# A change to a kernel

A Trainium2 kernel in raw Bass. Each change is traced through the code before it is run; then its result is given, and at the end why.

## The inputs

From the reference program:

~~~python
kernel_name = 'mk_gnn_resnorm_d4_gnn_r16_b4ee9a'
~~~

The reference program's inputs, by name, type and shape:

~~~text
x: float32 [6250, 128]
src: int32 [200000]
dst: int32 [200000]
edge_attr_3: float32 [200000, 3]
edge_weight1: float32 [200000, 1]
L0_gnn_t_emb: float32 [128]
L0_gnn_g1: float32 [128]
L0_gnn_bn1: float32 [128]
L0_gnn_W1: float32 [128, 128]
L0_gnn_b1: float32 [128]
L0_gnn_Wt1: float32 [128, 128]
L0_gnn_bt1: float32 [128]
L0_gnn_g2: float32 [128]
L0_gnn_bn2: float32 [128]
L0_gnn_W2: float32 [128, 128]
L0_gnn_b2: float32 [128]
L0_gnn_Wt2: float32 [128, 128]
L0_gnn_bt2: float32 [128]
L1_gnn_W: float32 [128, 128]
L1_gnn_att_src: float32 [4, 32]
L1_gnn_att_dst: float32 [4, 32]
L1_gnn_bias: float32 [128]
L2_gnn_Wq: float32 [128, 128]
L2_gnn_bq: float32 [128]
L2_gnn_Wk: float32 [128, 128]
L2_gnn_bk: float32 [128]
L2_gnn_Wv: float32 [128, 128]
L2_gnn_bv: float32 [128]
L2_gnn_We1: float32 [128, 1]
L2_gnn_be1: float32 [128]
L2_gnn_We2: float32 [8, 128]
L2_gnn_be2: float32 [8]
L2_gnn_Wo: float32 [128, 128]
L2_gnn_bo: float32 [128]
L2_gnn_ln_g: float32 [128]
L2_gnn_ln_b: float32 [128]
L3_gnn_W_msg: float32 [256, 128]
L3_gnn_b_msg: float32 [128]
L3_gnn_W_upd: float32 [256, 128]
L3_gnn_b_upd: float32 [128]
~~~

## The kernel

This version passes the check below. Parts that the changes do not touch are left out, as marked.

~~~python
import itertools
import math
from contextlib import ExitStack
import concourse.bass as bass
from concourse import mybir
F32 = mybir.dt.float32
BF16 = mybir.dt.bfloat16
I32 = mybir.dt.int32
ALU = mybir.AluOpType
ACT = mybir.ActivationFunctionType
AX = mybir.AxisListType
P = 128
N = 6250
C = 128
# ... lines 15 to 19 left out
BC = 7
NCH = NB // BC
# ... lines 22 to 27 left out
H1, D1 = 4, 32
H2, D2 = 8, 16
A1 = C + H1
# ... lines 31 to 47 left out
SIDE = 8
# ... lines 49 to 60 left out
assert NB % BC == 0 and 0 < LAST <= EC and EC % (2 * BODY) == 0 and T % P == 0
# ... lines 62 to 73 left out
class Link:
    def __init__(self, sem):
        self.sem, self.base, self.n, self.turn, self.per = sem, 0, 0, 0, 0
    def loop(self, turn, per):
        self.base += self.n
        self.turn, self.per, self.n = turn, per, 0
    def end(self, turns):
        assert self.n == self.per, (self.n, self.per)
        self.base += turns * self.per
        self.turn, self.per, self.n = 0, 0, 0
# ... lines 84 to 89 left out
def allocate(nc, ctx, a, out):
# ... lines 91 to 101 left out
    k.sem = phase_sem
# ... lines 103 to 109 left out
    k.tab_a_dram = dram("tab_a", (NP, H1))
# ... lines 111 to 118 left out
    k.ident = sb("ident", [P, P])
# ... lines 120 to 137 left out
    k.nodev = sb("nodev", [P, NB, 2 * H1])
    k.asrc = sb("asrc", [P, NB, H1])
    k.wide = k.acc[:, 0:BODY * 2 * C].rearrange("p (m c) -> p m c", c=2 * C)
    k.maxa = sb("maxa", [P, NB * H1])
# ... lines 142 to 147 left out
    room = sb("room", [P, sum(sizes)])
    ends = [sum(sizes[:m + 1]) for m in range(4)]
    k.gat = room[:, 0:ends[0]].rearrange("p (m c) -> p m c", c=A2)
    k.oneh = room[:, ends[0]:ends[1]].rearrange("p (m c) -> p m c", c=P)
    k.hot_t = room[:, ends[1]:ends[2]].rearrange("p (m c) -> p m c", c=G * P)
    k.wk = room[:, ends[2]:ends[3]]
    k.chunk_room = room
    k.tmp = sb("tmp", [P, 256])
    k.offs = sb("offs", [P, NB1])
    k.st = sb("st", [P, BC, 16])
    k.psum_pair = [ctx.enter_context(nc.psum_tensor(f"banks{i}", [P, 1024], F32))[:, :] for i in range(4)]
    k.psum = [k.psum_pair[i // 2][:, i % 2 * 512:(i % 2 + 1) * 512] for i in range(8)]
# ... lines 160 to 184 left out
    k.cell_src = room[:, 0:Q // 2].bitcast(BF16)
    spots = [room[:, Q // 2 + m * HOT:Q // 2 + (m + 1) * HOT] for m in range(3)]
# ... lines 187 to 196 left out
    k.message_strips = k.strips[2:4] + [room[:, 0:HALF_NP]]
# ... lines 198 to 208 left out
def load_phase(nc, k):
# ... lines 210 to 212 left out
    link = Link(k.sem("const_step"))
    pattern = k.h[:, :, :].rearrange("p b c -> p (b c)")
    with nc.Block() as block:
        @block.sync
        def _(sp):
# ... lines 218 to 223 left out
            def load_rows(dst, src, lo, up):
                load(dst[lo:up, :], src[lo * EC:up * EC].rearrange("(p c) -> p c", c=EC))
# ... lines 226 to 247 left out
        def _(act):
            act.wait_ge(filled, 2)
            half = TD // 2
            rows = k.by_src_dram.rearrange("(p s r) f -> p s (r f)", p=P, s=2)
            for s in range(2):
                act.dma_start(rows[:, s, :], pattern[:, 0:half * 4]).then_inc(zero_done, 16)
            rows = k.by_dst_dram.rearrange("(p s r) f -> p s (r f)", p=P, s=2)
            for s in range(2):
                act.dma_start(rows[:, s, :], pattern[:, half * 4:half * 6]).then_inc(zero_done, 16)
            act.wait_ge(zero_done, 64)
        @block.gpsimd
        def _(pool):
            pool.iota(k.ramp_i[:, :], pattern=[[1, P]], base=0, channel_multiplier=0).then_inc(iotas, 1)
            pool.iota(k.idx[:, 0:NG], pattern=[[1, NG]], base=0, channel_multiplier=0).then_inc(iotas, 1)
            pool.iota(k.row_i[:, :], pattern=[[1, 1]], base=0, channel_multiplier=1).then_inc(iotas, 1)
        @block.vector
        def _(dve):
            half = TD // 2
            dve.memset(k.raw_s[96:EP, :], NP).then_inc(padded, 1)
            dve.memset(k.raw_d[96:EP, :], NP).then_inc(padded, 1)
            dve.memset(k.w_f[96:EP, :], 0.0).then_inc(padded, 1)
            link(dve, dve.memset(pattern[:, 0:half * 6], 0.0))
            p4 = pattern[:, 0:half * 4].rearrange("p (r f) -> p r f", f=4)
            p2 = pattern[:, half * 4:half * 6].rearrange("p (r f) -> p r f", f=2)
            dve.memset(p4[:, :, 1:2], PAD).then_inc(filled, 1)
            dve.memset(p2[:, :, 1:2], PAD).then_inc(filled, 1)
            dve.memset(k.ones[:, :], 1.0)
            dve.wait_ge(iotas, 3)
            dve.tensor_copy(k.loc[:, 0:NG], k.idx[:, 0:NG])
            link(dve, dve.tensor_copy(k.ramp[:, :], k.ramp_i[:, :]))
            link(dve, dve.tensor_copy(k.row[:, :], k.row_i[:, :]))
            dve.tensor_scalar(k.ident[:, :], k.ramp[:, :], k.row[:, 0:1], None, ALU.is_equal)
            dve.tensor_scalar(k.ident_bf[:, :], k.ramp[:, :], k.row[:, 0:1], None, ALU.is_equal)
            dve.tensor_scalar(k.lower[:, :], k.ramp[:, :], k.row[:, 0:1], None, ALU.is_lt)
            dve.tensor_copy(k.ramp_pair[:, :, 0], k.ramp[:, :])
            dve.tensor_copy(k.ramp_pair[:, :, 1], k.ramp[:, :])
            dve.tensor_scalar(k.below[:, :], k.ramp[:, :], k.row[:, 0:1], None, ALU.is_gt)
            dve.tensor_scalar(k.upto[:, :], k.ramp[:, :], k.row[:, 0:1], None, ALU.is_ge).then_inc(k.const, 1)
def fields_phase(nc, k):
    link = Link(k.sem("field_step"))
    with nc.Block() as block:
        @block.vector
        def _(dve):
            dve.tensor_copy(k.src_rec[:, :, 2], k.w_f)
            dve.memset(k.src_rec[:, :, 3], 0.0)
            link(dve, dve.tensor_scalar(k.shifted, k.raw_d, 7, None, ALU.arith_shift_right))
            dve.tensor_copy(k.dhi_bf, k.shifted)
            link(dve, dve.tensor_copy(k.dhi, k.shifted))
            link(dve, dve.tensor_scalar(k.shifted, k.raw_d, P - 1, None, ALU.bitwise_and))
            dve.tensor_copy(k.dlo_bf, k.shifted)
            link(dve, dve.tensor_scalar(k.mask, k.dhi, float(NB), PAD, ALU.is_ge, ALU.mult))
            link(dve, dve.tensor_tensor(k.dst_rec[:, :, 1], k.shifted, k.mask, ALU.add))
            dve.tensor_scalar(k.src_rec[:, :, 0], k.raw_d, float(NP - 1), None, ALU.min)
            dve.tensor_scalar(k.dst_rec[:, :, 0], k.raw_s, float(NP - 1), None, ALU.min)
            link(dve, dve.tensor_scalar(k.shifted, k.raw_s, 7, None, ALU.arith_shift_right))
            link(dve, dve.tensor_copy(k.shi_bf, k.shifted))
            link(dve, dve.tensor_scalar(k.shifted, k.raw_s, P - 1, None, ALU.bitwise_and))
            link(dve, dve.tensor_scalar(k.mask, k.shi_bf, float(NB), PAD, ALU.is_ge, ALU.mult))
            dve.tensor_tensor(k.src_rec[:, :, 1], k.shifted, k.mask, ALU.add)
            dve.tensor_scalar(k.shi64_bf, k.shi_bf, 64.0, None, ALU.mult)
            dve.scalar_tensor_tensor(k.cell_key, k.shi_bf, 64.0, k.dhi, ALU.mult, ALU.add)
# ... lines 309 to 317 left out
def count_phase(nc, k):
    made, taken, zeroed, summed, drained, turned, rounded, ended, compared, tabled = (k.sem("count_" + n) for n in (
        "made", "taken", "zeroed", "summed", "drained", "turned", "rounded", "ended", "compared", "tabled"))
    tallied, dst_summed, dst_rounded, dst_compared, dst_tabled = (k.sem("count_" + n) for n in (
        "tallied", "dst_summed", "dst_rounded", "dst_compared", "dst_tabled"))
    link = Link(k.sem("count_step"))
# ... lines 324 to 335 left out
    end, total = k.st[0:NB, 0, 3:4], k.st[0:NB1, 0, 4:5]
# ... lines 337 to 340 left out
    groups_i, groups = k.tmp[0:NB1, 64:64 + NB1].bitcast(I32), k.tmp[0:NB1, 128:128 + NB1]
    before, shift = k.tmp[0:NB1, 192:192 + NB1], k.cell_shift[0:NB1, :]
    count, base = k.cell_count[0:NB1, :], k.cell_base[0:NB1, :]
    with nc.Block() as block:
        @block.vector
        def _(dve):
# ... lines 347 to 357 left out
            with dve.Fori(1, TURNS // 2) as i:
# ... lines 359 to 361 left out
            dve.wait_ge(turned, 1)
            dve.tensor_copy(k.deg[:, :], degrees[:, 0:NB])
            link(dve, dve.tensor_copy(count, cells))
            dve.sem_inc(tallied, 1)
# ... lines 366 to 378 left out
            link(dve, dve.tensor_tensor_scan(before, groups, k.zeros[0:NB1, 0:NB1], 0.0, ALU.add, ALU.add))
            link(dve, dve.tensor_tensor(before, before, groups, ALU.subtract))
            link(dve, dve.scalar_tensor_tensor(shift, before, float(GE), sums[0:NB1, 64:64 + NB1], ALU.mult, ALU.add))
            dve.wait_ge(ended, 1)
            link(dve, dve.tensor_scalar(first, prefix[0:NB1, 0:1], float(GE), None, ALU.mult))
            link(dve, dve.tensor_copy(end, prefix[0:NB, 1:2]))
            link(dve, dve.tensor_scalar(base, base, first, None, ALU.add))
            dve.tensor_tensor(shift, shift, base, ALU.subtract)
            dve.tensor_scalar(past, k.loc[0:NB, 0:NG], end, None, ALU.is_ge).then_inc(compared, 1)
            link(dve, dve.tensor_copy(dst_end, prefix[0:NB, 2:3]))
            dve.tensor_scalar(dst_past, k.loc[0:NB, 0:NG], dst_end, None, ALU.is_ge).then_inc(dst_compared, 1)
            for which, done, bank in (("src", tabled, 4), ("dst", dst_tabled, 6)):
# ... lines 391 to 393 left out
                dve.tensor_scalar(table[0:1, 0:512], k.psum[bank][0:1, 0:512], float(NB - 1), None, ALU.min)
                dve.tensor_scalar(table[0:1, 512:NG], k.psum[bank + 1][0:1, 0:NG - 512], float(NB - 1), None, ALU.min)
        @block.tensor
        def _(pe):
            pe.wait_ge(zeroed, 1)
            pe.matmul(counts, none[:, 0:NB1], none[:, 0:BOTH], start=True, stop=False, skip_group_check=True)
            with pe.Fori(0, TURNS // 2) as i:
# ... lines 401 to 409 left out
            pe.transpose(cells, by_to[:, 0:NB1], k.ident[0:NB1, 0:NB1])
            pe.transpose(degrees, by_to[:, NB1:BOTH], k.ident[0:NB1, 0:NB1]).then_inc(turned, 1)
# ... lines 412 to 430 left out
class Stream:
    def __init__(self, k):
        self.k = k
        self.made, self.turned, self.turn_copied, self.spread, self.ranked, self.added, self.table_copied, \
            self.looked, self.picked, self.slotted = (k.sem("stream_" + n) for n in (
                "made", "turned", "turn_copied", "spread", "ranked", "added", "table_copied", "looked", "picked",
                "slotted"))
        self.link = Link(k.sem("stream_step"))
        self.shifted = k.sem("stream_shifted")
        size = NB1 * 8
        room = k.chunk_room
        hots = [room[:, m * size:(m + 1) * size].bitcast(BF16).rearrange("p (o c i) -> p o c i", o=8, i=2)
                for m in range(4)]
        self.hot_s, self.hot_d = hots[0:2], hots[2:4]
        room = room[:, 4 * size:]
        self.turn_sb = [room[0:NB1, m * 512:(m + 1) * 512] for m in range(2)]
        room = room[:, 1024:]
        self.tables = [room[0:NB1, m * P:m * P + 2 * NB1] for m in range(4)]
        room = room[:, 4 * P:]
        self.matches = [room[:, m * P:(m + 1) * P] for m in range(4)]
        room = room[:, 4 * P:]
        self.chosen = [room[:, m * 64:m * 64 + NB1] for m in range(8)]
        room = room[:, 8 * 64:]
        take = lambda m: room[:, m * 32:(m + 1) * 32].rearrange("p (s t) -> p s t", s=2)
# ... lines 455 to 462 left out
    def vector(self, dve):
        k, link = self.k, self.link
# ... lines 465 to 468 left out
        def body(i, r, first, last, count=None):
# ... lines 470 to 506 left out
        with dve.Fori(1, TURNS // 2 - 1) as i:
            link.loop(i - 1, 10)
            body(i * 2, 0, False, False)
            body(i * 2 + 1, 1, False, False)
        link.end(TURNS // 2 - 2)
        body(TURNS - 2, 0, False, False)
        body(TURNS - 1, 1, False, True)
    def tensor(self, pe):
        k = self.k
        pe.matmul(self.table, k.ident[0:NB1, 0:NB1], k.cell_base[0:NB1, :], start=True, stop=False,
                  skip_group_check=True).then_inc(self.added, 1)
        def turn(i, r, g, first):
# ... lines 519 to 523 left out
            last.then_inc(self.turned, 1)
# ... lines 525 to 559 left out
        with pe.Fori(1, TURNS // 2 - 1) as i:
# ... lines 561 to 564 left out
    def scalar(self, act):
        k = self.k
        def copy_turn(i, g, first):
            act.wait_ge(self.turned, i * 4 + g + 1)
# ... lines 569 to 583 left out
        with act.Fori(1, TURNS - 1) as i:
            body(i, False, False)
        body(TURNS - 1, False, True)
class Incidence:
    def __init__(self, nc, k):
        self.nc, self.k = nc, k
        self.spanned, self.placed, self.split, self.chosen, self.used, self.addressed, self.numbered = (
            k.sem("incidence_" + n) for n in ("spanned", "placed", "split", "chosen", "used", "addressed", "numbered"))
        self.link = Link(k.sem("incidence_step"))
# ... lines 593 to 609 left out
        self.number, self.valid, self.last, self.value, self.first, self.apart = (
            acc[:, m * 32:m * 32 + QJ] for m in range(6))
        acc = acc[:, 192:]
        self.low, self.up, self.scale, self.spare_i, self.spare, self.spare_1, self.back, self.sign, self.stride, \
            self.start, self.sixteenth, self.place = (acc[:, m:m + 1] for m in range(12))
        self.place_i = acc[:, 12:13].bitcast(I32)
        self.low, self.up, self.scale = self.low[0:NB, :], self.up[0:NB, :], self.scale[0:NB, :]
        self.spare_i = self.spare_i.bitcast(I32)
    def vector(self, dve):
        k, link = self.k, self.link
# ... lines 620 to 641 left out
        link(dve, dve.tensor_copy(self.up, table[:, 0, NB - 1:NB]))
        dve.wait_ge(self.numbered, 2)
        link(dve, dve.tensor_copy(self.of_row, self.of_row.bitcast(I32)))
        for m in range(8):
            numbers = self.of_row[:, m * QC:(m + 1) * QC]
            link(dve, dve.tensor_scalar(self.past, numbers, self.up, None, ALU.is_ge))
# ... lines 648 to 660 left out
        dve.sem_inc(self.split, 1)
        for b, (j, n) in enumerate(self.loads):
# ... lines 663 to 672 left out
            dve.sem_inc(self.used, 1)
# ... lines 674 to 698 left out
    def tensor(self, pe):
# ... lines 700 to 704 left out
        for b, (j, n) in enumerate(self.loads):
            if b >= 8:
                pe.wait_ge(self.used, b - 7)
# ... lines 708 to 724 left out
class Scatter:
# ... lines 726 to 732 left out
    def gpsimd(self, pool, lo, up, slotted=None, extra=None):
        for t in range(lo, up):
            if slotted and t % ROUND_COLUMNS == 0:
                pool.wait_ge(slotted, t // ROUND_COLUMNS + 1)
            if extra and t == lo + 4 * ROUND_COLUMNS:
                extra(pool)
            turn, r = divmod((t - lo) // HALF, self.SETS)
            if (t - lo) % HALF == 0 and turn:
# ... lines 741 to 744 left out
        for r in range(self.SETS):
            pool.wait_ge(self.scattered[r], ((up - lo) // HALF - r + self.SETS - 1) // self.SETS * HALF * 16)
def rank_phase(nc, k):
    turned = k.sem("we2_turned")
    scatter, head, stream, incidence = Scatter(k, "src"), Scatter(k, "dst"), Stream(k), Incidence(nc, k)
    with nc.Block() as block:
        @block.gpsimd
        def _(pool):
            incidence.gpsimd(pool)
            scatter.gpsimd(pool, 0, EC, slotted=stream.slotted)
            head.gpsimd(pool, 0, HEAD)
        @block.sync
        def _(sp):
            incidence.sync(sp)
        @block.scalar
        def _(act):
            stream.scalar(act)
        @block.tensor
        def _(pe):
            pe.transpose(k.psum[7][:, 0:H2], k.we2[:, :], k.ident[0:H2, 0:H2]).then_inc(turned, 1)
            stream.tensor(pe)
            pe.wait_ge(stream.slotted, TURNS)
            incidence.tensor(pe)
        @block.vector
        def _(dve):
            dve.wait_ge(turned, 1)
            dve.tensor_copy(k.we2t[:, :], k.psum[7][:, 0:H2])
            stream.vector(dve)
            incidence.vector(dve)
def second_scatter_phase(nc, k):
    scatter = Scatter(k, "dst")
    loaded, turned, copied, rowed, halved, sined, taken = (k.sem("cut_" + s) for s in (
        "loaded", "turned", "copied", "rowed", "halved", "sined", "taken"))
# ... lines 778 to 784 left out
    link = Link(k.sem("cut_step"))
# ... lines 786 to 795 left out
    both = T // (2 * SIDE)
    def store(eng, c, j, s):
        _, places = nc.values_load_multi_w_load_instructions(
            k.addr_row[c][:, bass.ds(j * SUB + s * SIDE, SIDE)],
            engines=[(mybir.EngineType.SP, mybir.EngineType.Activation)[c]], min_val=0, max_val=NB * NP + 31,
            skip_runtime_bounds_check_because="cell addresses are made from block numbers below NB")
        for m, place in enumerate(places):
# ... lines 803 to 805 left out
    with nc.Block() as block:
        @block.gpsimd
        def _(pool):
            def cell_rows(pool):
                pool.wait_ge(rowed, 32 * (T // P))
                for j in range(QJ):
                    pool.indirect_dma_start(
                        k.cell_rows[:, j, :], None, k.inc_rows_dram,
                        bass.IndirectOffsetOnAxis(k.inc_col[:, j:j + 1], axis=0)).then_inc(gathered, 16)
            scatter.gpsimd(pool, HEAD, EC, extra=cell_rows)
        @block.sync
        def _(sp):
            sp.dma_start(rec, k.by_src_dram.rearrange("(p t) f -> p t f", p=P)[:, 0:T, :]).then_inc(loaded, 16)
            for m in range(T // P):
                sp.wait_ge(copied, m + 1)
# ... lines 821 to 838 left out
            with sp.Fori(0, both - 1) as j:
# ... lines 840 to 843 left out
            with sp.Fori(both - 1, CELL_TURNS) as j:
# ... lines 845 to 856 left out
        def _(pe):
            pe.wait_ge(loaded, 16)
            for m in range(T // P):
                if m >= 2:
                    pe.wait_ge(copied, m - 1)
                for u, f in enumerate((0, 1, 2)):
                    last = pe.transpose(k.psum[m % 2][:, u * P:(u + 1) * P], rec[:, m * P:(m + 1) * P, f], k.ident[:, :])
                last.then_inc(turned, 1)
            pe.wait_ge(copied, T // P)
            for b, (j, n) in enumerate(rounds):
# ... lines 867 to 869 left out
                for u in range(n):
                    last = pe.matmul(flag[:, u * P:(u + 1) * P],
                                     k.inc_flag[:, j + u:j + u + 1].to_broadcast([P, P]), k.ident[:, :],
                                     start=True, stop=True)
                if j + n == QJ:
                    last = pe.matmul(flag[:, n * P:(n + 1) * P],
                                     k.inc_flag[:, QJ:QJ + 1].to_broadcast([P, P]), k.ident[:, :],
# ... lines 877 to 880 left out
                for u in range(n):
                    pe.matmul(to[:, u * P:(u + 1) * P], k.cell_rows[:, j + u, 0:P], k.ident[:, :], start=True, stop=False)
                    last = pe.matmul(to[:, u * P:(u + 1) * P], k.inc_neg[:, j + u:j + u + 1].to_broadcast([P, P]),
                                     k.ident[:, :], start=False, stop=True)
                last.then_inc(mapped, 1)
                for u in range(n):
                    last = pe.matmul(frm[:, u * P:(u + 1) * P], k.cell_rows[:, j + u, P:2 * P], k.ident[:, :],
# ... lines 888 to 916 left out
            with pe.Fori(1, both) as j:
                body(j, False, True)
            with pe.Fori(both, CELL_TURNS) as j:
                body(j, False, False)
        @block.scalar
        def _(act):
# ... lines 923 to 925 left out
            for b, (j, n) in enumerate(rounds):
                for m, out in enumerate((k.cell_flag, k.cell_dst, k.cell_src)):
# ... lines 928 to 942 left out
            def body(j, first, units, kept_units):
                for s in range(2):
# ... lines 945 to 947 left out
                    before = (j, 0) if s else (j - 1, 1)
                    if first and not s:
                        continue
                    if kept_units[s]:
                        for b in range(U):
                            keep_bias(before[0], before[1] * U + b)
                    store(act, 1, *before)
            act.wait_ge(addressed, 48)
            body(0, True, True, (False, True))
            with act.Fori(1, both) as j:
                body(j, False, True, (True, True))
            body(both, False, False, (True, False))
            with act.Fori(both + 1, CELL_TURNS) as j:
# ... lines 961 to 963 left out
        def _(dve):
            dve.wait_ge(loaded, 16)
            for m in range(T // P):
                dve.wait_ge(turned, m + 1)
                if m >= 4:
                    dve.wait_ge(rowed, 32 * (m - 3))
                dve.tensor_copy(rows[m % 4], k.psum[m % 2][:, 0:3 * P]).then_inc(copied, 1)
# ... lines 971 to 982 left out
            dve.wait_ge(copied, T // P)
            dve.sem_inc(taken, 1)
# ... lines 985 to 990 left out
            def collect(j, s, first):
                for m in range(SIDE):
                    if m % 4 == 0:
                        dve.wait_ge(grown, j * 4 + s * 2 + m // 4 + 1)
                    for c in range(2):
# ... lines 996 to 999 left out
                        before = k.ones[:, :] if first and m == 0 else k.cells[:, c * SIDE + (m - 1) % SIDE, :]
                        dve.scalar_tensor_tensor(
                            k.cells[:, c * SIDE + m, :], before,
# ... lines 1003 to 1009 left out
            with dve.Fori(1, CELL_TURNS) as j:
# ... lines 1011 to 1023 left out
def prepare_phase(nc, k):
    turned, copied, summed, spread, plus_one, rooted = (k.sem("prep_" + n) for n in (
        "turned", "copied", "summed", "spread", "plus_one", "rooted"))
    link = Link(k.sem("prep_step"))
# ... lines 1028 to 1030 left out
    with nc.Block() as block:
        @block.sync
        def _(sp):
            sp.dma_start(k.x[:, 0:NB - 1, :], k.a["x"][0:(NB - 1) * P, :].rearrange("(b p) c -> p b c", p=P))\
                .then_inc(x_loaded, 16)
            sp.dma_start(k.bias_dram, k.big[:, :]).then_inc(spilled, 16)
            sp.wait_ge(x_clear, 1)
            sp.dma_start(k.x[0:REM, NB - 1, :], k.a["x"][(NB - 1) * P:N, :]).then_inc(x_loaded, 16)
            sp.wait_ge(x_loaded, 32)
            sp.wait_ge(spilled, 16)
        @block.tensor
        def _(pe):
            for m, n in enumerate(turn):
                last = pe.transpose(k.psum[0][:, m * C:(m + 1) * C], k.w[n][:, :], k.ident[:, :])
            last.then_inc(turned, 1)
            pe.wait_ge(spread, 1)
            pe.matmul(k.psum[2][:, 0:C], temb_rep, k.w["L0_gnn_Wt1"][:, :], start=True, stop=True)
            pe.matmul(k.psum[2][:, C:2 * C], temb_rep, k.w["L0_gnn_Wt2"][:, :], start=True, stop=True)\
                .then_inc(summed, 1)
        @block.scalar
        def _(act):
            act.wait_ge(plus_one, 1)
            act.activation(k.dinv[:, :], k.dinv[:, :], ACT.Sqrt).then_inc(rooted, 1)
        @block.vector
        def _(dve):
            dve.memset(k.x[:, NB - 1, :], 0.0).then_inc(x_clear, 1)
            dve.tensor_scalar(k.dinv[:, :], k.deg[:, :], 1.0, None, ALU.add).then_inc(plus_one, 1)
            dve.tensor_scalar(temb_rep, k.ones[:, :], k.temb[:, 0:1], None, ALU.mult).then_inc(spread, 1)
            dve.wait_ge(turned, 1)
            for m, n in enumerate(turn):
                dve.tensor_copy(k.w[n][:, :], k.psum[0][:, m * C:(m + 1) * C])
            dve.wait_ge(rooted, 1)
            link(dve, dve.reciprocal(k.dinv[:, :], k.dinv[:, :]))
            dve.wait_ge(summed, 1)
            for m, (b, bt) in enumerate((("L0_gnn_b1", "L0_gnn_bt1"), ("L0_gnn_b2", "L0_gnn_bt2"))):
                link(dve, dve.tensor_tensor(k.v[b][:, :], k.v[b][:, :], k.v[bt][:, :], ALU.add))
                link(dve, dve.tensor_tensor(k.v[b][:, :], k.v[b][:, :], k.psum[2][:, m * C:(m + 1) * C],
                                            ALU.add))
# ... lines 1069 to 1075 left out
        def _(sp):
            sp.dma_start(rec, source.rearrange("(p t) f -> p t f", p=P)[:, 0:T, :]).then_inc(loaded, 16)
            if which == "dst":
                sp.dma_start(k.big[:, :], k.bias_dram).then_inc(k.restored, 16)
            else:
                sp.wait_ge(k.restored, 16)
        @block.vector
        def _(dve):
            dve.wait_ge(loaded, 16)
            dve.tensor_copy(k.idx[:, 0:T], rec[:, :, 0])
            dve.tensor_copy(k.loc[:, 0:T], rec[:, :, 1])
            dve.memset(k.loc[:, T:T + G], PAD)
def pass_phase(nc, k, name, which, table, row, kind):
    n = name + "_"
    hot, turned, copied, looked, scored, weighed, ready, ready_too, matched, reduced, added = (
        k.sem(n + s) for s in ("hot", "turned", "copied", "looked", "scored", "weighed", "ready",
# ... lines 1092 to 1094 left out
    link = Link(k.sem(n + "step"))
# ... lines 1096 to 1105 left out
    looks = {"gat": 2 * H1, "logit": C}.get(kind, 0)
# ... lines 1107 to 1112 left out
    diag = k.acc[:, 0:MAX_RING * G * H1 * P].rearrange("p (s t h c) -> p s t h c", s=MAX_RING, t=G, h=H1)
    peaks = k.wk[:, 0:2 * H1].rearrange("p (s h) -> p s h", s=2)
    sums = k.wk[:, 0:G * H1].rearrange("p (t h) -> p t h", h=H1)
    z = k.wk[:, G * H1:3 * G * H1].rearrange("p (s t h) -> p s t h", s=2, h=H1)
# ... lines 1117 to 1120 left out
        _, values = nc.values_load_multi_w_load_instructions(
            blocks[0:1, bass.ds(at, count)], engines=[eng.engine], min_val=0, max_val=NB - 1,
            skip_runtime_bounds_check_because="the table holds block numbers clamped to the last block")
# ... lines 1124 to 1127 left out
    def turns(eng, stages, reads=None):
# ... lines 1129 to 1133 left out
        with eng.Fori(1, IT) as i:
# ... lines 1135 to 1155 left out
    used = {"logit": scored}.get(kind, matched)
    with nc.Block() as block:
# ... lines 1158 to 1162 left out
        if from_lists:
            @block.sync
            def _(sp):
                for q in range(QUARTERS):
                    load_quarter(sp, 0, q)
                with sp.Fori(1, IT) as i:
                    for q in range(QUARTERS):
                        sp.wait_ge(matched, i * GB + (q + 1) * (QUARTER // G) - GB)
                        load_quarter(sp, i, q)
        if keeps:
            rows, lo, up = keeps
            @block.sync
            def _(sp):
                with sp.Fori(0, IT) as i:
                    for q in range(QUARTERS):
                        for m in range(q * QUARTER, (q + 1) * QUARTER):
                            sp.wait_ge(k.gathered[m], i * 16 + base + 16)
                        columns = bass.ds((i * BODY + q * QUARTER) * (up - lo), QUARTER * (up - lo))
                        sp.dma_start(rows[:, columns].rearrange("p (m c) -> p m c", c=up - lo),
                                     far[:, q * QUARTER:(q + 1) * QUARTER, lo:up]).then_inc(kept[q], 16)
                for q in range(QUARTERS):
                    sp.wait_ge(kept[q], IT * 16)
        @block.gpsimd
        def _(pool):
# ... lines 1187 to 1197 left out
            for first in range(0, T, QUARTER):
                if first >= BODY:
                    pool.wait_ge(used, (first - BODY + QUARTER) // G)
                    if keeps:
                        pool.wait_ge(kept[first % BODY // QUARTER], first // BODY * 16)
                    pool.sem_inc(k.passed, 1)
# ... lines 1204 to 1208 left out
        def _(act):
            def turn_hot(g, i, j):
                act.wait_ge(turned, g + 1)
                act.activation(k.hot_t[:, j % 2, :], tb[j % 2][:, 0:G * P], ACT.Copy).then_inc(copied, 1)
# ... lines 1213 to 1220 left out
            def diagonals(g, i, j):
                arrived(act, i, j)
                wait(act, matched, g + 1 - MAX_RING)
                for t in range(G):
                    for hd in range(H1):
                        if (t, hd) != (G - 1, H1 - 1):
                            last = act.activation(diag[:, j % MAX_RING, t, hd, :], k.ident[:, :], ACT.Copy,
# ... lines 1228 to 1236 left out
        def _(pe):
            def turn(g, i, j):
                pe.wait_ge(hot, g + 1)
                wait(pe, copied, g - 1)
                for t in range(G):
                    last = pe.transpose(tb[j % 2][:, t * P:(t + 1) * P], k.oneh[:, ring(j) + t, :],
                                        k.ident[:, :])
                last.then_inc(turned, 1)
            def look(g, i, j):
                b = block_number(pe, g, j)
                pe.wait_ge(copied, g + 1)
# ... lines 1248 to 1282 left out
        def _(dve):
# ... lines 1284 to 1294 left out
            def diagonal(g, i, j):
                arrived(dve, i, j)
                wait(dve, matched, g + 1 - MAX_RING)
                dve.tensor_scalar(diag[:, j % MAX_RING, G - 1, H1 - 1, :], k.ident[:, :],
                                  k.gat[:, ring(j) + G - 1, A1 - 1:A1], None, ALU.mult).then_inc(ready_too, 1)
            def reduce_peaks(g, i, j):
                dve.wait_ge(matched, g + 1)
                wait(dve, added, g - 1)
                view = k.psum_pair[j % MAX_RING].rearrange("p (t h c) -> p h t c", t=G, h=H1)
                dve.tensor_reduce(peaks[:, j % 2, :], view, AX.XY, ALU.max).then_inc(reduced, 1)
            def take_peaks(g, i, j):
# ... lines 1306 to 1308 left out
                mine = k.maxa[:, bass.ds(b * H1, H1)]
# ... lines 1310 to 1312 left out
            def sum_scores(g, i, j):
# ... lines 1314 to 1316 left out
                dve.tensor_tensor(sums, k.gat[:, ring(j):ring(j) + G, C:A1], endpoint_values(j)[:, :, 0:H1],
# ... lines 1318 to 1321 left out
            def lower_scores(g, i, j):
                dve.wait_ge(leaned, g + 1)
                dve.tensor_tensor(sums, sums, endpoint_values(j)[:, :, H1:2 * H1], ALU.subtract)\
# ... lines 1325 to 1329 left out
            def message(g, i, j):
                dve.wait_ge(weighed, g + 1)
                rows = k.gat[:, ring(j):ring(j) + G, 0:C].rearrange("p t (h c) -> p t h c", h=H1)
                wts = k.gat[:, ring(j):ring(j) + G, C:C + H1].unsqueeze(3).to_broadcast([P, G, H1, D1])
# ... lines 1334 to 1371 left out
def gather_phase(nc, k, name, rows, strips, total):
# ... lines 1373 to 1375 left out
    summed, drained_a, drained_v, turned, out_a, out_v = (k.sem(n + s) for s in (
        "summed", "drained_a", "drained_v", "turned", "out_a", "out_v"))
# ... lines 1378 to 1383 left out
    with nc.Block() as block:
        @block.sync
        def _(sp):
            for m, (half, src) in enumerate(steps):
                if m >= ring:
                    sp.wait_ge(summed, (m - ring + 1) * BANKS)
                sp.dma_start(strips[m % ring], cells[src, :, half * HALF_NP:(half + 1) * HALF_NP])\
                    .then_inc(loaded[m % ring], 16)
        @block.tensor
        def _(pe):
            for m, (half, src) in enumerate(steps):
                pe.wait_ge(loaded[m % ring], 16 * (m // ring + 1))
                for b in range(BANKS):
                    if half and src == 0:
                        if b in mine_a:
                            pe.wait_ge(drained_a, b + 1)
                        else:
                            pe.wait_ge(drained_v, b - 3)
                    pe.matmul(k.psum[b][:, 0:WID], rows[:, src, :], strips[m % ring][:, b * WID:(b + 1) * WID],
                              start=(src == 0), stop=(src == NB - 1)).then_inc(summed, 1)
            pe.wait_ge(drained_a, 2 * len(mine_a))
            pe.wait_ge(drained_v, 2 * len(mine_v))
            for g, (b, width) in enumerate(quads):
                if g >= 8:
                    pe.wait_ge((out_a, out_v)[g % 2], (g - 8) // 2 + 1)
                for u in range(width):
                    last = pe.transpose(k.psum[g % 8][:, u * P:(u + 1) * P], k.acc[:, (b + u) * P:(b + u + 1) * P],
                                        k.ident[:, :])
                last.then_inc(turned, 1)
        @block.scalar
        def _(act):
            for half in range(2):
                for b in mine_a:
                    act.wait_ge(summed, (half * NB + NB - 1) * BANKS + b + 1)
                    to, frm = drain(half, b)
                    act.activation(to, frm, ACT.Copy).then_inc(drained_a, 1)
            for g, (b, width) in enumerate(quads):
                if g % 2 == 0:
                    act.wait_ge(turned, g + 1)
                    act.activation(total[:, b * P:(b + width) * P], k.psum[g % 8][:, 0:width * P], ACT.Copy)\
                        .then_inc(out_a, 1)
        @block.vector
        def _(dve):
            for half in range(2):
                for b in mine_v:
                    dve.wait_ge(summed, (half * NB + NB - 1) * BANKS + b + 1)
                    to, frm = drain(half, b)
                    dve.tensor_copy(to, frm).then_inc(drained_v, 1)
            for g, (b, width) in enumerate(quads):
                if g % 2:
                    dve.wait_ge(turned, g + 1)
                    dve.tensor_copy(total[:, b * P:(b + width) * P], k.psum[g % 8][:, 0:width * P]).then_inc(out_v, 1)
class Chunk:
    def __init__(self, nc, k, name):
        self.nc, self.k, self.name = nc, k, name
        self.link = Link(k.sem(name + "_step"))
        self.rows_ready, self.turned, self.copied, self.product, self.asked, self.given, self.to_store, \
            self.stored = (k.sem(f"{name}_{s}") for s in (
                "rows_ready", "turned", "copied", "product", "asked", "given", "to_store", "stored"))
# ... lines 1443 to 1450 stand in the diff
        k, link, st = self.k, self.link, self.k.st
        for b in range(BC):
            last = dve.bn_stats(st[:, b, 0:6], src[:, b, :])
        link(dve, last)
        dve.sem_inc(k.passed, 1)
        for b in range(BC):
            last = dve.bn_aggr(st[:, b, 6:8], st[:, b, 0:6])
        link(dve, last)
        dve.tensor_scalar(st[:, :, 8], st[:, :, 7], EPS, None, ALU.add).then_inc(self.asked, 1)
        self.ask(dve, i, n, per)
        link(dve, dve.reciprocal(st[:, :, 10], st[:, :, 9]))
        for b in range(BC):
            last = dve.tensor_scalar(dst[:, b, :], src[:, b, :], st[:, b, 6:7], st[:, b, 10:11],
                                     ALU.subtract, ALU.mult)
        link(dve, last)
    def bc(self, vector):
        return vector.unsqueeze(1).to_broadcast([P, BC, C])
def by_blocks(tensor, i):
    return tensor[:, bass.ds(i * BC, BC), :]
def by_heads(rows, heads):
    return rows.rearrange("p b (h d) -> p b h d", h=heads)
def halves():
    return ((0, 0, 4), (1, 4, BC))
def dense_phase(nc, k, name, before, after, mats, jobs, stores=()):
    c = Chunk(nc, k, name)
    link = c.link
# ... lines 1477 to 1495 stand in the diff
                        last.then_inc(c.copied, 1)
                    else:
# ... lines 1498 to 1525 stand in the diff
                            .then_inc(c.stored, 16)
                    sp.wait_ge(c.stored, i * (16 * len(stores)) + 16 * len(stores))
                    sp.sem_inc(c.room, 1)
def product(k, m):
    return k.psum_pair[1 + m][:, 0:BC * C].rearrange("p (b c) -> p b c", c=C)
def sqrt_job(c, act):
    return act.activation(c.k.st[:, :, 9], c.k.st[:, :, 8], ACT.Sqrt)
def silu_job(c, act):
    return act.activation(c.s, c.s, ACT.Silu)
def stage_gcn_in(k):
    def before(c, dve, i):
        link = c.link
        c.norm(dve, i, 1, 1, by_blocks(k.x, i), c.y)
        link(dve, dve.tensor_tensor(c.y, c.y, c.bc(k.v["L0_gnn_g1"][:, :]), ALU.mult))
        dve.tensor_tensor(c.y, c.y, c.bc(k.v["L0_gnn_bn1"][:, :]), ALU.add).then_inc(c.rows_ready, 1)
    before.links = 5
    return before, gcn_out(k)
def gcn_out(k):
    def after(c, dve, i):
        link = c.link
        inv = k.dinv[:, bass.ds(i * BC, BC)].unsqueeze(2).to_broadcast([P, BC, C])
        link(dve, dve.tensor_tensor(by_blocks(k.h, i), product(k, 0), inv, ALU.mult))
    after.links = 1
    return after
def gcn_sum(k, c, dve, i, bias):
    link = c.link
    inv = k.dinv[:, bass.ds(i * BC, BC)].unsqueeze(2).to_broadcast([P, BC, C])
    acc = k.total[:, bass.ds(i * (BC * C), BC * C)].rearrange("p (b c) -> p b c", c=C)
# ... lines 1554 to 1557 left out
def stage_gcn_mid(k):
    def before(c, dve, i):
        link = c.link
# ... lines 1561 to 1563 left out
        dve.tensor_tensor(c.y, c.y, c.bc(k.v["L0_gnn_bn2"][:, :]), ALU.add).then_inc(c.rows_ready, 1)
    before.links = 7
    return before, gcn_out(k)
def stage_gcn_out(k):
    def before(c, dve, i):
        link = c.link
# ... lines 1570 to 1574 left out
        copy(dve, c.y, x).then_inc(c.rows_ready, 1)
    before.links = 8
    def after(c, dve, i):
        link = c.link
        h = by_blocks(k.h, i)
        link(dve, copy(dve, h, product(k, 0)))
        link(dve, dve.tensor_tensor(c.s, h, c.bc(k.v["L1_gnn_att_src"][:, :]), ALU.mult))
        link(dve, dve.tensor_reduce(by_blocks(k.asrc, i), by_heads(c.s, H1), AX.X, ALU.add))
        link(dve, dve.tensor_tensor(c.s, h, c.bc(k.v["L1_gnn_att_dst"][:, :]), ALU.mult))
        link(dve, dve.tensor_reduce(by_blocks(k.nodev, i)[:, :, 0:H1], by_heads(c.s, H1), AX.X, ALU.add))
    after.links = 5
    return before, after
def extreme_phase(nc, k, name, src, width, use):
    turned, diagonal, spread, ready = (k.sem(f"{name}_{s}") for s in ("turned", "diagonal", "spread", "ready"))
    link = Link(k.sem(name + "_step"))
    part = k.tmp[:, 32:32 + width]
    top = k.tmp[0:width, 64:65]
    diag = k.tmp[0:width, 96:96 + width]
    with nc.Block() as block:
        @block.vector
        def _(dve):
            src(dve, link, part)
            dve.sem_inc(ready, 1)
            dve.wait_ge(turned, 1)
            link(dve, dve.tensor_reduce(top, k.psum[0][0:width, 0:P], AX.X, ALU.max))
            dve.tensor_scalar(diag, k.ident[0:width, 0:width], top, None, ALU.mult).then_inc(diagonal, 1)
            dve.wait_ge(spread, 1)
            link(dve, dve.tensor_copy(k.tmp[:, 0:width], k.psum[1][:, 0:width]))
            use(dve, link)
        @block.tensor
        def _(pe):
            pe.wait_ge(ready, 1)
            pe.transpose(k.psum[0][0:width, 0:P], part, k.ident[:, :]).then_inc(turned, 1)
            pe.wait_ge(diagonal, 1)
            pe.matmul(k.psum[1][:, 0:width], k.ones[0:width, :], diag, start=True, stop=True)\
                .then_inc(spread, 1)
def shift_phase(nc, k):
    stored, to_store, room = k.sem("shift_stored"), k.sem("shift_to_store"), k.sem("shift_room")
# ... lines 1613 to 1615 left out
    def use(dve, link):
        low = k.tmp[:, 0:H1].unsqueeze(1).to_broadcast([P, NB, H1])
        link(dve, dve.tensor_tensor(k.asrc[:, :, :], k.asrc[:, :, :], low, ALU.add))
        link(dve, dve.tensor_tensor(k.nodev[:, :, 0:H1], k.nodev[:, :, 0:H1], low, ALU.subtract))
        link(dve, dve.tensor_scalar(k.asrc[:, :, :], k.asrc[:, :, :], 0.0, None, ALU.max))
    extreme_phase(nc, k, "low", src, H1, use)
    with nc.Block() as block:
        @block.sync
        def _(sp):
            rows = k.tab_h_dram.rearrange("(b p) c -> p b c", p=P)
            with nc.allow_non_contiguous_dma(reason="four floats beside each row"):
                sp.dma_start(k.tab_a_dram.rearrange("(b p) c -> p b c", p=P), k.asrc[:, :, :])\
                    .then_inc(stored, 16)
                sp.dma_start(rows[:, :, 0:C], k.h[:, :, :]).then_inc(stored, 16)
                sp.dma_start(rows[:, :, C:A1], k.asrc[:, :, :]).then_inc(stored, 16)
            sp.wait_ge(stored, 48)
def leaky(dve, link, out, rows, tmp):
    link(dve, dve.tensor_scalar(tmp, rows, 0.2, None, ALU.mult))
    link(dve, dve.tensor_tensor(out, rows, tmp, ALU.max))
def gat_maximum_phase(nc, k):
    asked, given = k.sem("self_asked"), k.sem("self_given")
    link = Link(k.sem("self_step"))
    with nc.Block() as block:
        d = k.nodev[:, :, 0:H1]
        m = k.nodev[:, :, H1:2 * H1]
        maxa = k.maxa[:, :].rearrange("p (b h) -> p b h", h=H1)
        tmp = k.wk[:, 0:NB * H1].rearrange("p (b h) -> p b h", h=H1)
        tmp2 = k.wk[:, NB * H1:2 * NB * H1].rearrange("p (b h) -> p b h", h=H1)
        @block.vector
        def _(dve):
            link(dve, dve.tensor_tensor(maxa, maxa, d, ALU.add))
            leaky(dve, link, m, maxa, tmp)
            link(dve, dve.tensor_tensor(tmp2, k.asrc[:, :, :], d, ALU.add))
            leaky(dve, link, maxa, tmp2, tmp)
            dve.tensor_tensor(maxa, maxa, m, ALU.subtract).then_inc(asked, 1)
        @block.scalar
        def _(act):
            act.wait_ge(asked, 1)
            act.activation(maxa, maxa, ACT.Exp).then_inc(given, 1)
            act.wait_ge(given, 1)
def stage_gat_out(k):
    def tanh_job(c, act):
        return act.activation(c.s, c.s, ACT.Tanh)
    def before(c, dve, i):
        link = c.link
        acc = k.acc[:, bass.ds(i * (BC * A1), BC * A1)].rearrange("p (b c) -> p b c", c=A1)
        own = k.maxa[:, bass.ds(i * (BC * H1), BC * H1)].rearrange("p (b h) -> p b h", h=H1)
# ... lines 1663 to 1669 stand in the diff
        link(dve, dve.tensor_tensor(by_heads(c.s, H1), by_heads(c.s, H1),
                                    den.unsqueeze(3).to_broadcast([P, BC, H1, D1]), ALU.mult))
        dve.tensor_tensor(c.s, c.s, c.bc(k.v["L1_gnn_bias"][:, :]), ALU.add).then_inc(c.asked, 1)
        c.ask(dve, i, 1, 2)
        x = by_blocks(k.x, i)
        link(dve, dve.tensor_tensor(c.s, c.s, x, ALU.add))
        c.norm(dve, i, 2, 2, c.s, x)
        copy(dve, c.y, x).then_inc(c.rows_ready, 1)
    before.links = 11
    def after(c, dve, i):
        link = c.link
        link(dve, dve.tensor_tensor(by_blocks(k.h, i), product(k, 0), c.bc(k.v["L2_gnn_bq"][:, :]), ALU.add))
# ... lines 1682 to 1688 stand in the diff
    lg = k.big[:, :].rearrange("p (t h) -> p t h", h=H2)
    def src(dve, link, part):
        link(dve, dve.tensor_reduce(part, k.big[:, :].rearrange("p (t h) -> p h t", h=H2), AX.X, ALU.max))
    def use(dve, link):
        top = k.tmp[:, 0:H2].unsqueeze(1).to_broadcast([P, T, H2])
        link(dve, dve.tensor_tensor(lg, lg, top, ALU.subtract))
    extreme_phase(nc, k, "top", src, H2, use)
    done = k.sem("exp_done")
    with nc.Block() as block:
        @block.scalar
        def _(act):
            act.activation(k.big[:, :], k.big[:, :], ACT.Exp).then_inc(done, 1)
            act.wait_ge(done, 1)
def stage_attention_out(k):
    def before(c, dve, i):
        link = c.link
        acc = k.acc[:, bass.ds(i * (BC * A2), BC * A2)].rearrange("p (b c) -> p b c", c=A2)
        den = c.s[:, 0, 0:BC * H2].rearrange("p (b h) -> p b h", h=H2)
        link(dve, dve.tensor_scalar(den, acc[:, :, C:A2], 1e-8, None, ALU.add))
        link(dve, dve.reciprocal(den, den))
        dve.tensor_tensor(by_heads(c.y, H2), by_heads(acc[:, :, 0:C], H2),
                          den.unsqueeze(3).to_broadcast([P, BC, H2, D2]), ALU.mult).then_inc(c.rows_ready, 1)
    before.links = 2
    def after(c, dve, i):
        link = c.link
        x = by_blocks(k.x, i)
        link(dve, dve.tensor_tensor(c.s, product(k, 0), c.bc(k.v["L2_gnn_bo"][:, :]), ALU.add))
# ... lines 1716 to 1721 left out
    after.links = 13
    return before, after
def stage_message_mid(k):
    def before(c, dve, i):
        copy(dve, c.y, by_blocks(k.x, i)).then_inc(c.rows_ready, 1)
    before.links = 0
    def after(c, dve, i):
        link = c.link
        link(dve, dve.tensor_tensor(c.s, product(k, 0), c.bc(k.v["L3_gnn_b_msg"][:, :]), ALU.add))
        times = k.deg[:, bass.ds(i * BC, BC)].unsqueeze(2).to_broadcast([P, BC, C])
        link(dve, dve.tensor_tensor(by_blocks(k.h, i), c.s, times, ALU.mult))
        part = k.big[:, bass.ds(i * (BC * C), BC * C)].rearrange("p (b c) -> p b c", c=C)
        link(dve, dve.tensor_tensor(part, product(k, 1), c.bc(k.v["L3_gnn_b_upd"][:, :]), ALU.add))
        link(dve, dve.tensor_tensor(part, part, by_blocks(k.x, i), ALU.add))
    after.links = 4
    return before, after
def stage_message_sum(k):
    def before(c, dve, i):
        acc = k.message_total[:, bass.ds(i * (BC * C), BC * C)].rearrange("p (b c) -> p b c", c=C)
        copy(dve, c.y, acc).then_inc(c.rows_ready, 1)
    before.links = 0
    def after(c, dve, i):
        c.link(dve, dve.tensor_tensor(by_blocks(k.h, i), by_blocks(k.h, i), product(k, 0), ALU.add))
    after.links = 1
    return before, after
def stage_message_out(k):
    def before(c, dve, i):
        copy(dve, c.y, by_blocks(k.h, i)).then_inc(c.rows_ready, 1)
    before.links = 0
    def after(c, dve, i):
        link = c.link
        part = k.big[:, bass.ds(i * (BC * C), BC * C)].rearrange("p (b c) -> p b c", c=C)
        link(dve, dve.tensor_tensor(c.s, part, product(k, 0), ALU.add))
        c.norm(dve, i, 1, 1, c.s, by_blocks(k.x, i))
    after.links = 5
    return before, after
# ... lines 1758 to 1761 left out
        def _(sp):
            sp.dma_start(k.out[0:(NB - 1) * P, :].rearrange("(b p) c -> p b c", p=P), k.x[:, 0:NB - 1, :])\
                .then_inc(stored, 16)
            sp.dma_start(k.out[(NB - 1) * P:N, :], k.x[0:REM, NB - 1, :]).then_inc(stored, 16)
            sp.wait_ge(stored, 32)
def build(nc, a, out):
    with ExitStack() as ctx:
# ... lines 1769 to 1790 left out
        before, after, tanh_job = stage_gat_out(k)
        run(dense_phase, "gat_out", before, after, [k.w[n] for n in ("L2_gnn_Wq", "L2_gnn_Wk", "L2_gnn_Wv")],
# ... lines 1793 to 1819 left out
~~~

## The check

Each version is built for the chip and then run in the instruction-level simulator with its race detector on. The run must end, and the outputs must be finite and agree with the reference within bounds. A version can fail by a data race, a semaphore race, a deadlock, NaN or inf, wrong values, a read of memory that it has not written, or a refusal by the build. The simulator fills memory that was never written with NaN and refuses most reads of bytes that still belong to an earlier tile.

## Change 1, to the kernel above

~~~diff
--- before.py
+++ after.py
@@ -1443,8 +1443,11 @@
         self.room = k.sem(name + "_room")
         f = k.chunk_room
         w = BC * C
-        self.y, self.yt, self.s, self.o = (f[:, m * w:(m + 1) * w].rearrange("p (b c) -> p b c", c=C)
-                                           for m in range(4))
+        parts = [f[:, m * w:(m + 1) * w].rearrange("p (b c) -> p b c", c=C) for m in range(6)]
+        self.ys, self.ss, self.yt, self.o = parts[0:2], parts[2:4], parts[4], parts[5]
+        self.used = k.sem(name + "_used")
+    def select(self, i):
+        self.y, self.s = self.ys[i % 2], self.ss[i % 2]
     def ask(self, dve, i, n, per):
         dve.wait_ge(self.given, i * per + n)
     def norm(self, dve, i, n, per, src, dst):
@@ -1477,19 +1480,28 @@
     with nc.Block() as block:
         @block.vector
         def _(dve):
-            with dve.Fori(0, NCH) as i:
-                link.loop(i, before.links + after.links)
+            def first_half(i):
+                c.select(i)
+                if stores and i >= 2:
+                    dve.wait_ge(c.room, i)
                 before(c, dve, i)
-                if mats:
-                    dve.wait_ge(c.product, i + 1)
+            first_half(0)
+            for i in range(NCH):
+                if i + 1 < NCH:
+                    first_half(i + 1)
+                c.select(i)
+                dve.wait_ge(c.product, i + 1)
                 after(c, dve, i)
-            link.end(NCH)
+                dve.sem_inc(c.used, 1)
         @block.scalar
         def _(act):
-            with act.Fori(0, NCH) as i:
+            for i in range(NCH):
+                c.select(i)
                 for n, job in enumerate(jobs):
                     if job == "turn":
                         act.wait_ge(c.turned, i + 1)
+                        if i:
+                            act.wait_ge(c.product, i)
                         for bank, lo, up in halves():
                             last = act.activation(c.yt[:, lo:up, :], k.psum[bank][:, 0:(up - lo) * C]
                                                   .rearrange("p (b c) -> p b c", c=C), ACT.Copy)
@@ -1498,28 +1510,31 @@
                         m = len([q for q in jobs[:n + 1] if q != "turn"])
                         act.wait_ge(c.asked, i * len([q for q in jobs if q != "turn"]) + m)
                         job(c, act).then_inc(c.given, 1)
-        if mats:
-            @block.tensor
-            def _(pe):
-                with pe.Fori(0, NCH) as i:
-                    pe.wait_ge(c.rows_ready, i + 1)
+        @block.tensor
+        def _(pe):
+            for i in range(NCH):
+                c.select(i)
+                pe.wait_ge(c.rows_ready, i + 1)
+                for bank, lo, up in halves():
+                    for b in range(lo, up):
+                        last = pe.transpose(k.psum[bank][:, (b - lo) * C:(b - lo + 1) * C], c.y[:, b, :],
+                                            k.ident[:, :])
+                last.then_inc(c.turned, 1)
+                pe.wait_ge(c.copied, i + 1)
+                if i:
+                    pe.wait_ge(c.used, i)
+                for m, mat in enumerate(mats):
                     for bank, lo, up in halves():
                         for b in range(lo, up):
-                            last = pe.transpose(k.psum[bank][:, (b - lo) * C:(b - lo + 1) * C], c.y[:, b, :],
-                                                k.ident[:, :])
-                    last.then_inc(c.turned, 1)
-                    pe.wait_ge(c.copied, i + 1)
-                    for m, mat in enumerate(mats):
-                        for bank, lo, up in halves():
-                            for b in range(lo, up):
-                                last = pe.matmul(k.psum[2 + 2 * m + bank][:, (b - lo) * C:(b - lo + 1) * C],
-                                                 c.yt[:, b, :], mat[:, :], start=True, stop=True)
-                    last.then_inc(c.product, 1)
+                            last = pe.matmul(k.psum[2 + 2 * m + bank][:, (b - lo) * C:(b - lo + 1) * C],
+                                             c.yt[:, b, :], mat[:, :], start=True, stop=True)
+                last.then_inc(c.product, 1)
         if stores:
             @block.sync
             def _(sp):
                 sp.sem_inc(c.room, 1)
-                with sp.Fori(0, NCH) as i:
+                for i in range(NCH):
+                    c.select(i)
                     sp.wait_ge(c.to_store, i + 1)
                     for table, rows in stores:
                         sp.dma_start(table.rearrange("(b p) c -> p b c", p=P)[:, bass.ds(i * BC, BC), :], rows(c))\
@@ -1663,7 +1678,7 @@
         rep = own.unsqueeze(3).to_broadcast([P, BC, H1, D1])
         link(dve, dve.tensor_tensor(by_heads(c.s, H1), by_heads(by_blocks(k.h, i), H1), rep, ALU.mult))
         link(dve, dve.tensor_tensor(c.s, c.s, acc[:, :, 0:C], ALU.add))
-        den = c.o[:, 0, 0:BC * H1].rearrange("p (b h) -> p b h", h=H1)
+        den = k.tmp[:, 0:BC * H1].rearrange("p (b h) -> p b h", h=H1)
         link(dve, dve.tensor_tensor(den, own, acc[:, :, C:A1], ALU.add))
         link(dve, dve.tensor_scalar(den, den, 1e-16, None, ALU.add))
         link(dve, dve.reciprocal(den, den))
@@ -1682,7 +1697,6 @@
         dve.wait_ge(c.room, i + 1)
         link(dve, dve.tensor_tensor(c.o, product(k, 1), c.bc(k.v["L2_gnn_bk"][:, :]), ALU.add))
         dve.tensor_tensor(c.s, product(k, 2), c.bc(k.v["L2_gnn_bv"][:, :]), ALU.add).then_inc(c.to_store, 1)
-        dve.wait_ge(c.room, i + 2)
     after.links = 2
     return before, after, tanh_job
 def softmax_phase(nc, k):
~~~

### Trace

1. The diff, hunk by hunk.
   - `Chunk.__init__`: four slices of `k.chunk_room` become six, each `w = BC * C` = 896 floats. `ys` and `ss` are pairs, `yt` and `o` single. A semaphore `used` and a method `select(i)` are new.
   - Vector body: a Python loop over `NCH`, with `first_half(i + 1)` before `after` of `i`. It adds a `c.room` wait for `i >= 2` and `dve.sem_inc(c.used, 1)` after each `after`.
   - Scalar body: unrolled, with a wait on `c.product` before `yt` is overwritten.
   - Tensor body: unrolled, with a wait on `c.used` before the matmuls into banks 2 to 7. The `if mats` guards go.
   - Sync body: unrolled, with `select`.
   - `stage_gat_out`: `den` moves from `c.o` to `k.tmp[:, 0:28]`, and the closing `dve.wait_ge(c.room, i + 2)` is removed.

2. Does six times 896 fit? The slices end at 5376 floats in `room`, of width `sum(sizes)`. The lines that set `sizes` are left out, so the total cannot be formed. `parts[0:2]`, `[2:4]`, `[4]`, `[5]` do not overlap. The matter stays open and the verdict does not rest on it.

3. Do names point at the right slot in each engine's body? `self.y` and `self.s` are Python attributes, and each body calls `c.select(i)` in its own loop while it is being traced. On Vector, `first_half(1)` selects slot 1, then `c.select(0)` returns to slot 0 before `after` of 0. `tanh_job` and `rows(c)` evaluate after the `select` in their own loops. Names are consistent.

4. `y`, slot by slot. Trip 0: `first_half(0)` writes `ys[0]`, `first_half(1)` writes `ys[1]`. In trip 1 `first_half(2)` writes `ys[0]` again. Before that, trip 0 has passed `dve.wait_ge(c.product, 1)`. PE increments `product` on its last matmul of trip 0, which follows the transposes that read `ys[0]`, and the Trainium skill says matmuls start and complete in program order. At i = 6 no further first half runs. Closed by the product wait.

5. `yt` and banks 0 and 1. Scalar writes `yt` at i = 1 after `act.wait_ge(c.product, 1)`, so the matmuls of trip 0 have read it; at i = 6 it waits for 6. PE transposes of trip 1 into banks 0 and 1 come after `pe.wait_ge(c.copied, 1)`, which follows Scalar's two copies out. No overlap here.

6. Can the new order deadlock? In `stage_gat_out` both asks are in `before`. Scalar serves chunk 0, turns 0, then serves chunk 1; Vector asks for chunk 1 before it waits for product 1, and PE needs only `rows_ready` 1 and `copied` 1 for that. PE's trip 1 waits for `used` 1, which Vector gives after `after` of 0. In `stage_message_out` the ask is in `after`: Scalar turns 0, then waits for the ask of chunk 0, which Vector reaches once product 1 arrives. No cycle shows.

7. `c.room` by value. Sync increments once at the start, then once per completed store. `first_half(2)` waits for 2, so the store of chunk 0, which reads `ss[0]`, has landed. `after` of 1 waits for 2, so `o` of chunk 0 is stored before it is rewritten. At i = 6 the waits are 6 in the first half (chunk 4 stored) and 7 in `after` (chunk 5 stored). The DMA side is guarded. Sync still waits for `c.stored` at each trip, so the end is covered too.

8. `den` in `k.tmp[:, 0:28]`: 256 columns exist, and the first access is the linked `tensor_tensor` that writes `den`. Only Vector uses it in this phase's printed lines. It is also an ordinary SBUF operand for Vector.

9. Who guards banks 2 to 7 against the next trip's matmuls? PE: `if i: pe.wait_ge(c.used, i)`. Vector: `after(c, dve, i)` and then `dve.sem_inc(c.used, 1)`. That increment is an instruction of its own, not a `then_inc` on a reader of PSUM. The Trainium skill's PSUM page says that sequencer-only instructions such as nops and semaphore operations wait only for earlier instructions to be dispatched, so an increment there is no completion signal. Does each `after` therefore end with its product reads completed?
   - `gcn_out` ends in `link(dve, ...)`, and the code elsewhere puts a bare `sem_inc` after a linked instruction, as in `link(dve, last)` then `dve.sem_inc(k.passed, 1)`. The body of the link call is left out, but `bn_aggr`, which reads `st` right after that link, treats it as completion.
   - `stage_message_sum` and `stage_message_mid` also link their product reads. `stage_message_out` links its read and then runs the norm.

10. `stage_gat_out` differs. Its `after` reads product 0 in a linked instruction, then product 1 linked into `c.o`, and last `dve.tensor_tensor(c.s, product(k, 2), ...).then_inc(c.to_store, 1)`. This last one has no link and no wait. `product(k, 2)` is `psum_pair[3]`, banks 6 and 7. The removed `dve.wait_ge(c.room, i + 2)` followed it: room reached i + 2 only after Sync had seen `to_store` and stored the chunk, so it implied that this read had finished. Now `sem_inc(c.used, 1)` comes directly behind.

11. Is PE held some other way? Trip 1 on PE waits for `rows_ready` 2 and `copied` 2. Both can be met before `after` of 0 runs, since `first_half(1)` precedes it, and Scalar's turn waits only for `turned` 2 and `product` 1. The only remaining wait is `used` 1. PE never waits for `to_store` or `room`. So matmuls with m = 2 write `psum[6]` and `psum[7]` with no ordering after Vector's read of 896 floats from them. The m = 0 and m = 1 matmuls come first, which gives time but no order. The pattern repeats for i = 2 to 6.

12. Does another wait on Vector close it? After `sem_inc`, trip 1 runs `first_half(2)` with `dve.wait_ge(c.room, 2)`, which implies the read is done, but it follows the increment and cannot hold it back.

13. Weighing. Names, `y`, `yt`, `o` and the stores are ordered, and no cycle was found. The width of `room` is unseen. The printed lines show one access without order: Vector's read of banks 6 and 7 in `stage_gat_out` against PE's matmuls of the next trip, which are also two engines on one bank. A race detector should report it whatever the simulated timing. The forecast is a data race in the `gat_out` phase.

Verdict before the run: it fails with a data race (chance of passing: 12 in 100).

### Result

The version failed with a data race.

~~~text
PsumBankConflict: PSUM bank conflict (core 0): PE WRITE(banks3) and the earlier DVE READ(banks3) both use PSUM bank 6, partitions 0-31, and nothing orders them: the earlier instruction is DVE instruction #22253 and engine PE is only synchronized with DVE instructions through #22252.
Prior Instruction I-27647 : DVE TensorTensor wait:S[gat_out_step_209]>=24 out=[dt.float32@room_set+1792:[[5760, 128], [1, 896]]] in=[dt.float32@banks3_set:[[1024, 128], [1, 896]], dt.float32@v_L2_gnn_bv_set:[[128, 128], [0, 7], [1, 128]]] op=AluOpType.add  update:S[gat_out_to_store_216]++1
Current Instruction I-28045 :  PE Matmult out=[dt.float32@banks3_set:[[1024, 128], [1, 128]]] in=[dt.float32@m_L2_gnn_Wv_set:[[128, 128], [1, 128]], dt.float32@room_set+3584:[[5760, 128], [1, 128]]] start_tensor_calc=True stop_tensor_calc=True tile_size=(128, 128) tile_position=(0, 0) 
~~~

## Trying a fix

Step 10 found it: instruction #22253, which reads `banks3` and updates `gat_out_to_store`, is unlinked, so `used` orders PE only through #22252. The repair can delay `sem_inc(c.used, 1)` until that read completes. Vector waiting on `to_store` suffices; the removed room wait would also await the store.

~~~diff
--- before.py
+++ after.py
@@ -1698,4 +1698,5 @@
         link(dve, dve.tensor_tensor(c.o, product(k, 1), c.bc(k.v["L2_gnn_bk"][:, :]), ALU.add))
         dve.tensor_tensor(c.s, product(k, 2), c.bc(k.v["L2_gnn_bv"][:, :]), ALU.add).then_inc(c.to_store, 1)
+        dve.wait_ge(c.to_store, i + 1)
     after.links = 2
     return before, after, tanh_job
~~~

The last product read of chunk i brings `to_store` to i + 1, so `used` now rises after it. The next increment of `to_store` is Vector's own, after this wait, and no other engine is needed to satisfy it, so neither a semaphore race nor a deadlock appears. The message's row width of 5760 holds the 5376 floats. The later phases have not yet run under this change, and the left-out parts of attention and message code remain the main risk. Chance of passing: 83 in 100.

The patched version passed the check.

The run confirms that waiting for the unlinked read before `used` clears the message, and that the later phases pass as well; it was not run on a chip. The patch cures the fault. It keeps both `room` waits as the change left them and gives up only Vector's freedom to go on while that read finishes. The wait could equally stand in `dense_phase` before `dve.sem_inc(c.used, 1)`, under `if stores`. `k.tmp` for `den` was not tested alone.

## Why change 1 failed

The deciding rule is in the Trainium skill's PSUM page: the increment of a trailing sequencer instruction waits only for the dispatch of earlier work, not for its completion.

Before the change, `c.room` reached i + 2 only after the store that waits for `to_store`. Vector's next `rows_ready` came after that wait, so PE was held.

A chip lacks that order too: the same page says two engines on one bank and quadrant collide, with wrong data. Whether the accesses overlap in time there is not run.

The trace in hindsight. The forecast was right. Step 10 decided it, with step 11 excluding every other wait on PE. Step 2 left the width of `room` open on unseen lines: the message prints a row of 5760 floats, and 6 × 896 = 5376 fits. Step 9 rested on the unprinted call of `Link`; the reader's wait for `gat_out_step` at 24, which is 11 + 11 + 2 links, agrees with its reading. Step 6's absence of a deadlock, argued with the job lists left out, is supported by the patched version, which differs from the failing one only by one wait.

To carry over. When a bare `sem_inc` releases memory, such as PSUM banks, to another engine, check that a wait or an explicit drain before it implies that the last reader has completed. A release attached to the last reader itself as its completion increment needs no such wait. For each removed wait, list the reads whose completion it implied.
